# Involution block and top-two mixture-of-experts feed-forward with layer norms and residuals

A Trainium2 kernel in raw Bass, and a series of changes to it. Each change is traced through the code, then its result is given.

The image is handled in seven chunks of eight rows, and each engine walks the same list of beats, 64 to a chunk. The sync queue loads units of four rows, stores their normalized form into the padded DRAM tensor `xpad`, and reloads it as windows in two channel halves. The tensor engine turns and reduces the units, builds involution kernels in `kg_bank`, and applies the copies held in `kb` to the windows in `win`; the vector engine masks the products and adds them into `t_row`. A second normalization, gating and the experts follow, with routed rows for the first six chunks and a dense expert phase for the last. Everything is ordered by counting semaphores such as `xn_ready`, `xn_out`, `kg_done`, `kb_act`, `main_done` and `const_loaded`.

## The inputs

The reference program's inputs, by name, type and shape:

~~~text
x: float32 [4, 56, 56, 128]
L0_conv_w_reduce: float32 [128, 32]
L0_conv_gamma: float32 [32]
L0_conv_beta: float32 [32]
L0_conv_mean: float32 [32]
L0_conv_var: float32 [32]
L0_conv_w_span: float32 [32, 784]
L0_conv_b_span: float32 [784]
L0_ffn_gate_w: float32 [128, 8]
L0_ffn_gate_b: float32 [8]
L0_ffn_W1: float32 [8, 128, 256]
L0_ffn_b1: float32 [8, 256]
L0_ffn_W2: float32 [8, 256, 128]
L0_ffn_b2: float32 [8, 128]
~~~

## The kernel

This version passes the check below. Parts that the changes do not touch are left out, as marked.

~~~python
from contextlib import ExitStack
import concourse.bass as bass
from concourse import mybir
F32 = mybir.dt.float32
F32R = mybir.dt.float32r
U32 = mybir.dt.uint32
I32 = mybir.dt.int32
ALU = mybir.AluOpType
ACT = mybir.ActivationFunctionType
AX = mybir.AxisListType
def metaformer_kernel(nc, x, w_reduce, gamma, beta, mean, var, w_span, b_span,
                      gate_w, gate_b, W1, b1, W2, b2, out):
    B, H, W, C = x.shape
    CR = w_reduce.shape[1]
    E = gate_w.shape[1]
    HID = W1.shape[2]
    K = 7
    G = w_span.shape[1] // (K * K)
    assert B == 4 and H == 56 and W == 56 and C == 128 and CR == 32 and HID == 256 and E == 8 and G == 16
    LN1_EPS, LN2_EPS, BN_EPS = 1e-6, 1e-5, 1e-3
    NC = H // 8
    PW = W // 8
    STRIPS = 4
    PATCHES = STRIPS * B * PW
    WIN = 14 * 8
    T = 2 * W
    COLS = STRIPS * B
    QUADS = 4
    STEPS = STRIPS * QUADS
    UNITS = H // 4
    KR = 3 * CR + 2
    IMG = 57 + WIN
    GSLOTS = 6
    POS = 16
    WSLOTS = 5
    HALF = B * PW * 64
    ROWS = H + 6
    NT = (2 * T * COLS) // 128 + E - 1
    XROWS = NT * 128
    ROW = HID + HID + 2 + C
    SLOTS = NT + 1
    LAST = NC - 1
    UNIT = [(g, e) for g in range(4) for e in range(E)]
    BIAS_AT = 4
    BEATS = 16 * QUADS
    START = 40
    VISITS = (0, 1, 2, 4, 6, 8, 10, 12, 14)
    PAIRS = (NT + 1) // 2
    SCATTER = (10, 35)
    GATHER = (43, 62)
    def part(m, count, total):
        return -(-m * total // count)
    def visit(beat):
        n, o = divmod(beat - BEATS - START, BEATS)
        if not 0 <= n < LAST or beat % 16 not in VISITS:
            return None
        return n, sum(1 for b in range(o) if (START + b) % 16 in VISITS)
    def pair_turned(n, i):
        if i == SLOTS - 1:
            return (n + 1, 0) if n + 1 < LAST else None
        return (n, i // 2 + 1) if i % 2 == 0 and i // 2 + 1 < PAIRS else None
    MIX_LAG = 3
    def rows_moved(o, span):
        lo, hi = span
        if not lo <= o < hi:
            return range(0)
        return range(part(o - lo, hi - lo, 2 * COLS), part(o - lo + 1, hi - lo, 2 * COLS))
    TURN = [11, 20, 29, 38]
    REDUCE = [b + 3 for b in TURN]
    ctx = ExitStack()
    with ctx:
        def sb(name, shape, dt=F32):
            return ctx.enter_context(nc.sbuf_tensor(name, shape, dt))
        def bank(name):
            return ctx.enter_context(nc.psum_tensor(name, [128, 512], F32))
        def sem(name):
            return ctx.enter_context(nc.semaphore(name))
        xpad = nc.dram_tensor("xpad", [2, 14, ROWS, B * PW * 64], F32, kind="Internal").ap()
        xrows = [nc.dram_tensor(f"xrows{i}", [XROWS, C], F32, kind="Internal").ap() for i in range(2)]
        yrows = [nc.dram_tensor(f"yrows{i}", [XROWS, C], F32, kind="Internal").ap() for i in range(2)]
# ... lines 81 to 166 left out
        kg = ctx.enter_context(nc.psum_tensor("kg", [128, 1024], F32))
# ... lines 168 to 196 left out
        pow1_done = sem("pow1_done")
        rstd1_ready = sem("rstd1_ready")
        xn_ready = sem("xn_ready")
        ln2_step = sem("ln2_step")
        ve2_ready = sem("ve2_ready")
        pow2_done = sem("pow2_done")
        rstd2_ready = sem("rstd2_ready")
        tn_ready = sem("tn_ready")
        xt_done = sem("xt_done")
        xnT_ready = sem("xnT_ready")
        feat_done = sem("feat_done")
        feat_read = sem("feat_read")
        feat_ready = sem("feat_ready")
        kg_done = sem("kg_done")
        kb_act = sem("kb_act")
        main_done = sem("main_done")
        conv_ready = sem("conv_ready")
        back_done = sem("back_done")
        t_added = sem("t_added")
        tnt_done = sem("tnt_done")
        tnT_ready = sem("tnT_ready")
        gate_done = sem("gate_done")
        logits_read = sem("logits_read")
        max_ready = sem("max_ready")
        ex_ready = sem("ex_ready")
        soft_step = sem("soft_step")
        rank_done = sem("rank_done")
        rank_read = sem("rank_read")
        pos_ready = sem("pos_ready")
        xt_pairs = sem("xt_pairs")
        xT_ready = sem("xT_ready")
# ... lines 228 to 244 left out
        SOFT = 31
        CONST = 11 + 2 * E
# ... lines 247 to 249 left out
        block = ctx.enter_context(nc.Block())
        def cols(tile, lo, count):
            return tile[:, lo * C:(lo + count) * C].rearrange("p (k c) -> p k c", c=C)
        def by_col(tile):
            return tile[:, :].rearrange("p (k e) -> p k e", e=E)
        def h_at(i):
            return hy_bank[i % 3]
        def turned_at(i):
            return hy_bank[i % 3][:, HID:2 * HID]
        def y_at(i):
            return hy_bank[i % 3][:, HID:HID + C]
        def xT_at(p):
            return xT[:, (p % 2) * 256:(p % 2 + 1) * 256]
        def hT_at(n, i):
            return hT[(NT * n + i) % 2]
        def staged_at(n, i):
            return staged[(NT * n + i) % 4]
        def bank_read(n, i):
            return NT * n + (max(i - 2, 0) if i else -1)
        def window_no(n, half, s):
            return 8 * n + 4 * half + s
        GROUPS = (NT + 3) // 4
        def tnT_at(n, g):
            return conv[g - 2] if n == LAST and g >= 2 else tnT[g % 2]
        def dense_h_bank(u, f):
            return (kg_bank[f], (e_bank, back)[f])[u % 2]
        def expert_cols(e, lo, count):
            return table[:, e * ROW + lo:e * ROW + lo + count]
        def unit_rows(u):
            if u in (2, 3):
                return t_row[2][:, (u - 2) * 8 * C:(u - 1) * 8 * C]
            return xs[u % 2][:, :]
        def unit_cols(u, lo, count):
            return unit_rows(u)[:, lo * C:(lo + count) * C].rearrange("p (k c) -> p k c", c=C)
        def early_set2(u):
            return u in (1, 3)
        def feat_bank(k):
            return back if k < 4 and k % 2 else misc
        def xnT_at(k):
            return conv[0] if k < 4 and k % 2 else xnT
        def r_lin_at(k):
            return conv[1] if k < 4 and k % 2 else r_lin
        def xn_written(eng, u, half):
            eng.wait_ge(xn_out[half][u % 4], 16 * 14 * (u // 4 + 1))
        ZEROS = [8, 6]
        def zero_borders(eng, half, sides=(0, 1)):
            if half == 0 and 0 in sides:
                for row in (0, ROWS - 3):
                    eng.dma_start(xpad[:, :, row:row + 3, :].rearrange("h j r f -> (h j) r f"),
                                  zeros[0:28, 0:B * PW * 64].unsqueeze(1).to_broadcast([28, 3, B * PW * 64])) \
                        .then_inc(zeros_out[0], 16)
            for side in sides:
                pw, j0 = ((0, 0), (PW - 1, 11))[side]
                for j in range(j0, j0 + 3):
                    to = xpad[half, j, 3:3 + H, :].rearrange("r (b p c) -> r b p c", b=B, p=PW)[:, :, pw, :]
                    eng.dma_start(to, zeros[0:H, 0:B * 64].rearrange("p (b c) -> p b c", b=B)) \
                        .then_inc(zeros_out[half], 16)
        @block.sync
        def _(sp):
            def load_x(u):
# ... lines 310 to 314 left out
                for hh in range(2):
                    for r in range(2):
                        row = 4 * u + 2 * hh + r
                        sp.dma_start(unit_cols(u, 4 * r, 4)[hh * W:(hh + 1) * W],
                                     x[:, row, :, :].rearrange("b w c -> w b c")).then_inc(x_loaded[u % 4], 16)
            def put_xn(u, halves=(0, 1)):
                sp.wait_ge(xn_ready, u + 1)
                for half in halves:
                    for hh in range(2):
                        for pw in range(PW):
                            w0, w1 = max(0, 8 * pw - 3), min(W, 8 * pw + 11)
                            row = 4 * u + 2 * hh + 3
                            j0 = w0 + 3 - 8 * pw
                            to = xpad[half, j0:j0 + w1 - w0, row:row + 2, :]
                            to = to.rearrange("j r (b p c) -> j (r b) p c", b=B, p=PW)[:, :, pw, :]
                            sp.dma_start(to, unit_cols(u, 0, 8)[hh * W + w0:hh * W + w1, :, half * 64:half * 64 + 64]) \
                                .then_inc(xn_out[half][u % 4], 16)
            def load_window(n, half, s):
                k = window_no(n, half, s)
                old = k - WSLOTS
                if old >= 0:
                    n0, m = divmod(old, 8)
                    sp.wait_ge(main_done, STEPS * n0 + 8 * (m // 4) + 4 + m % 4 + 1)
                last = min(UNITS - 1, (4 * n + s + 2) // 2)
                for u in (last - 1, last):
                    if u >= 0:
                        xn_written(sp, u, half)
                if n == 0:
                    for h in range(half + 1):
                        sp.wait_ge(zeros_out[h], 16 * ZEROS[h])
                row = 8 * n + 2 * s
                sp.dma_start(win[k % WSLOTS][:, :],
                             xpad[half, :, row:row + 8, :].rearrange("j r f -> j (r f)")) \
                    .then_inc(win_loaded[k % WSLOTS], 16)
            def load_t(n):
                if n >= 3:
                    sp.wait_ge(out_stored[n % 3], 16 * 8 * (n // 3))
                if n == 2:
                    sp.wait_ge(xt_done, 2 * 4)
                    for u in (2, 3):
                        for half in range(2):
                            xn_written(sp, u, half)
                for a in range(2):
                    for s in range(STRIPS):
                        sp.dma_start(cols(t_row[n % 3], 4 * s, 4)[a * W:(a + 1) * W],
                                     x[:, 8 * n + 2 * s + a, :, :].rearrange("b w c -> w b c")) \
                            .then_inc(t_loaded[n % 3], 16)
            def store_strip(n, s):
                for a in range(2):
                    sp.dma_start(out[:, 8 * n + 2 * s + a, :, :].rearrange("b w c -> w b c"),
                                 cols(t_row[n % 3], 4 * s, 4)[a * W:(a + 1) * W]).then_inc(out_stored[n % 3], 16)
            def store_out(n):
                sp.wait_ge(mixed, 2 * COLS * (n + 1))
                for s in range(STRIPS):
                    store_strip(n, s)
# ... lines 370 to 380 left out
            def store_rows(n, g):
                k = GROUPS * n + g
                have = min(4, NT - 4 * g)
                sp.wait_ge(y_out, NT * n + 4 * g + have)
                sp.dma_start(yrows[n % 2][4 * g * 128:(4 * g + have) * 128, :].rearrange("(i p) c -> p i c", p=128),
                             yo[k % 2][:, 0:have * C].rearrange("p (i c) -> p i c", c=C)).then_inc(y_stored[k % 2], 16)
            def zero_rows():
                for i in range(2):
                    rows = xrows[i].rearrange("(p k) c -> p (k c)", p=T)
                    for lo in range(0, XROWS // T, COLS):
                        hi = min(XROWS // T, lo + COLS)
                        sp.dma_start(rows[:, lo * C:hi * C], zeros[:, 0:(hi - lo) * C]).then_inc(rows_zero, 16)
            def load_experts(part_):
                tab = table[:, :].rearrange("p (e k) -> p e k", e=E)
# ... lines 395 to 407 left out
            load_x(1)
            sp.dma_start(wred3[:, :].rearrange("p (a d) -> p a d", a=3),
                         w_reduce.unsqueeze(1).to_broadcast([128, 3, CR])).then_inc(const_loaded, 16)
            for a in range(3):
                sp.dma_start(wk_raw[a * CR:(a + 1) * CR, :], w_span).then_inc(span_loaded, 16)
            sp.dma_start(wk_raw[3 * CR:KR, :], b_span.partition_broadcast(2)).then_inc(span_loaded, 16)
            load_x(2)
            load_x(3)
            sp.wait_ge(zeros_set, 1)
            zero_borders(sp, 0, (1,))
            put_xn(0, (0,))
            put_xn(1, (0,))
            load_window(0, 0, 0)
            load_window(0, 0, 1)
            put_xn(2, (0,))
            load_window(0, 0, 2)
            load_window(0, 0, 3)
            load_t(0)
            sp.dma_start(gate_sb[:, :], gate_w).then_inc(const_loaded, 16)
            sp.dma_start(gate_bias[:, :], gate_b.partition_broadcast(T)).then_inc(const_loaded, 16)
            zero_borders(sp, 1)
            for u in range(3):
                put_xn(u, (1,))
            for beat in range(BEATS * (NC + 1)):
                n, o = divmod(beat, BEATS)
                if n < NC:
                    if o == 0:
                        load_window(n, 1, 0)
                    if o == 8 and 2 * n + 3 < UNITS:
                        put_xn(2 * n + 3)
                    if o in (18, 20, 22):
                        load_window(n, 1, (o - 16) // 2)
                    if o == 21 and 2 * n + 4 < UNITS:
                        load_x(2 * n + 4)
                    if o == 24 and n + 1 < NC:
                        load_window(n + 1, 0, 0)
                    if n == 0 and o in (26, 30, 34, 38):
                        load_experts((o - 26) // 4)
                    if n == 0 and o == 27:
                        zero_rows()
                    if o == 45 and 2 * n + 4 < UNITS:
                        put_xn(2 * n + 4)
                    if o == 39 and 2 * n + 5 < UNITS:
                        load_x(2 * n + 5)
                    if o in (50, 52, 54) and n + 1 < NC:
# ... lines 453 to 481 left out
        def _(pool):
# ... lines 483 to 534 left out
            def keep_pace(beat):
                Q, j = divmod(beat, 16)
                if j % 2 and Q + 1 < QUADS * NC:
                    pool.wait_ge(kg_done, 16 * (Q + 1) + j + 1)
            def gather(n, i):
                c, k = divmod(i, 2)
# ... lines 541 to 578 left out
        def _(act):
            for v, a in enumerate((gamma, beta, mean, var)):
                with nc.allow_non_contiguous_dma(reason="384 values, once"):
                    for i in range(3):
                        act.dma_start(bn_in[i * CR:(i + 1) * CR, v:v + 1], a.unsqueeze(1)).then_inc(bn_loaded, 16)
            def apply1(u, lo=0, hi=8):
                if lo == 0:
                    act.wait_ge(rstd1_ready, u + 1)
# ... lines 587 to 590 left out
                if hi == 8:
                    ins.then_inc(xn_ready, 1)
            def take_xnT(k):
                act.wait_ge(xt_done, k + 1)
                if k >= 8:
                    act.wait_ge(gate_done, 4 * (k // 4 - 1))
                if k >= 4:
                    act.wait_ge(feat_done, k)
                elif k >= 2:
                    act.wait_ge(feat_done, k - 1)
                act.activation(xnT_at(k)[:, :], feat_bank(k)[:, 0:4 * T], ACT.Copy).then_inc(xnT_ready, 1)
            def features(k):
                u, r = divmod(k, 2)
                n = u // 2
                act.wait_ge(feat_done, k + 1)
                if n >= 2:
                    act.wait_ge(kg_done, 64 * (n - 1))
                if k >= 4:
                    act.wait_ge(feat_ready, k)
                elif k >= 2:
                    act.wait_ge(feat_ready, k - 1)
                at = slice((u % 2) * 8 * T + r * 4 * T, (u % 2) * 8 * T + (r + 1) * 4 * T)
                act.activation(rT[n % 2][0:3 * CR, at], feat_bank(k)[0:3 * CR, 0:4 * T], ACT.Relu,
                               bias=bn_bias[:, :], scale=bn_scale[:, :]).then_inc(feat_read, 1)
                act.activation(r_lin_at(k)[2 * CR:3 * CR, :], feat_bank(k)[2 * CR:3 * CR, 0:4 * T], ACT.Relu,
                               bias=bn_bias[2 * CR:3 * CR, :], scale=bn_scale[2 * CR:3 * CR, :]).then_inc(feat_read, 1)
            def take_kernels(Q, p):
                g = 4 * Q + p // 2
                act.wait_ge(kg_done, 16 * Q + 2 * p + 2)
                if g >= GSLOTS:
                    act.wait_ge(main_done, 4 * ((g - GSLOTS) // 4 + 1))
                lo = ((g % GSLOTS) * POS + 8 * (p % 2)) * PATCHES
                act.activation(kb[:, lo:lo + 8 * PATCHES].rearrange("p (h k) -> p h k", h=2),
                               kg[0:WIN, :].rearrange("p (h k) -> p h k", h=2)[:, :, 0:4 * PATCHES], ACT.Copy) \
                    .then_inc(kb_act, 1)
            def apply2(n, g):
                hf = g // 2
# ... lines 628 to 634 left out
                for k in range(4 * g, 4 * g + 4):
                    ins = act.activation(tn[:, k * C:(k + 1) * C], t_row[n % 3][:, k * C:(k + 1) * C], ACT.Identity,
                                         bias=nb2[:, k - 8 * hf:k - 8 * hf + 1], scale=rs2[:, k - 8 * hf:k - 8 * hf + 1])
                ins.then_inc(tn_ready, 1)
            def take_tnT(n, g):
                k = 4 * n + g
# ... lines 641 to 649 left out
            def exps(n):
                act.wait_ge(max_ready, n + 1)
                act.activation(ex[:, :], dl[:, :], ACT.Exp).then_inc(ex_ready, 1)
            def take_pair(n, p):
# ... lines 654 to 658 left out
                at = turned_at(2 * p - 2 if p else SLOTS - 1)
                act.activation(xT_at(p)[:, 0:have * 128], at[:, 0:have * 128], ACT.Copy).then_inc(xT_ready, 1)
            def gelus(n, i):
                m = NT * n + i
# ... lines 663 to 665 left out
                for f in range(2):
                    ins = act.activation(hT_at(n, i)[:, f * 128:(f + 1) * 128], h_at(i)[:, f * 128:(f + 1) * 128], ACT.Gelu,
                                         bias=staged_at(n, i)[:, 2 * HID + f:2 * HID + f + 1])
                ins.then_inc(gelu_done, 1)
            def expert_visit(n, i):
                if i < NT:
                    gelus(n, i)
                if pair_turned(n, i):
                    take_pair(*pair_turned(n, i))
            act.wait_ge(zeros_set, 1)
            zero_borders(act, 0, (0,))
            act.wait_ge(pool_const, 1)
            act.activation(xnT[:, 0:1], minus_half[:, 0:1], ACT.Copy)
            apply1(0)
            apply1(1)
            take_xnT(0)
            take_xnT(1)
            act.wait_ge(bn_ready, 2)
            features(0)
            apply1(2, 0, 4)
            take_xnT(2)
            features(1)
            apply1(2, 4, 8)
            take_xnT(3)
            features(2)
            features(3)
            for p in range(8):
                take_kernels(0, p)
            for beat in range(BEATS * (NC + 1)):
                n, o = divmod(beat, BEATS)
                Q, j = divmod(beat, 16)
                live = n < NC
                if live and Q + 1 < QUADS * NC and j % 2:
                    take_kernels(Q + 1, j // 2)
                if beat == BEATS + START - 1:
                    take_pair(0, 0)
                if visit(beat):
                    expert_visit(*visit(beat))
                if live:
                    for k in range(4):
                        if o == TURN[k] and 2 * n + 2 + k // 2 < UNITS:
                            take_xnT(2 * (2 * n + 2) + k)
                        if o == REDUCE[k] and 2 * n + 2 + k // 2 < UNITS:
                            features(2 * (2 * n + 2) + k)
                    if o in (1, 3, 5, 7) and 2 * n + 3 < UNITS:
                        apply1(2 * n + 3, o - 1, o + 1)
                    if o in (37, 39, 41, 43) and 2 * n + 4 < UNITS:
# ... lines 713 to 727 left out
            for u, (g, e) in enumerate(UNIT):
# ... lines 729 to 731 left out
                for f in range(2):
                    ins = act.activation(dense_hT[u % 2][:, f * 4 * T:(f + 1) * 4 * T], dense_h_bank(u, f)[:, 0:4 * T],
                                         ACT.Gelu, bias=expert_cols(e, 2 * HID + f, 1))
                ins.then_inc(dense_gelu, 1)
        @block.vector
        def _(dve):
            def moments(src, st, both_, diff, nm, vi, sq, ve, eps, count, step, ready, parts):
                if 0 in parts:
                    for k in range(8):
                        ins = dve.bn_stats(st[:, 6 * k:6 * k + 6], src[:, k, :])
                    ins.then_inc(step, 1)
                if 1 not in parts:
                    return
# ... lines 745 to 756 left out
            def moments1(u, parts=(0, 1)):
                if 0 in parts:
                    dve.wait_ge(x_loaded[u % 4], 64 * (u // 4 + 1))
                if u >= 4:
                    dve.wait_ge(rstd1_ready, u)
                elif u >= 2:
                    dve.wait_ge(rstd1_ready, u - 1)
                tiles = (st2, both2, diff2, nm2, vi2, sq2, ve2) if early_set2(u) else (st1, both1, diff1, nm1, vi1, sq1, ve1)
                moments(unit_cols(u, 0, 8), *tiles, LN1_EPS, u, ln1_step, ve1_ready, parts)
            def moments2(v, parts):
                n, hf = divmod(v, 2)
                dve.wait_ge(t_added, 2 * (QUADS * n + 3) + hf + 1)
                if v:
                    dve.wait_ge(rstd2_ready, v)
                else:
                    dve.wait_ge(rstd1_ready, 4)
                moments(cols(t_row[n % 3], 8 * hf, 8), st2, both2, diff2, nm2, vi2, sq2, ve2, LN2_EPS, v, ln2_step,
                        ve2_ready, parts)
            def take_conv(t):
                Q = t // STRIPS
                turn = 2 if Q % 3 == 1 else 0
                dve.wait_ge(main_done, t + 1)
                if t >= 2:
                    dve.wait_ge(back_done, t - 1)
                nc.vector.tensor_tensor(conv[t % 2][:, :].rearrange("p (g k) -> p g k", g=4),
                                        e_bank[:, 0:4 * T].rearrange("p (g k) -> p g k", g=4),
                                        group_mask[:, turn:turn + 4].unsqueeze(2).to_broadcast([128, 4, T]),
                                        ALU.mult).then_inc(conv_ready, 1)
            def add_back(Q, hf):
                n, q = divmod(Q, QUADS)
                dve.wait_ge(back_done, 4 * Q + (2 * hf + 2 if q else 4))
                if q == 0 and hf == 0:
                    dve.wait_ge(t_loaded[n % 3], 16 * 8 * (n // 3 + 1))
                to = cols(t_row[n % 3], 8 * hf, 8)[:, :, 32 * q:32 * q + 32]
                nc.vector.tensor_tensor(to, to, back[0:T, hf * 256:hf * 256 + 256].rearrange("p (k c) -> p k c", c=32),
                                        ALU.add).then_inc(t_added, 1)
            def feat_lo(k):
                dve.wait_ge(feat_read, 2 * k + 2)
                u, r = divmod(k, 2)
                at = slice((u % 2) * 8 * T + r * 4 * T, (u % 2) * 8 * T + (r + 1) * 4 * T)
                low = rT[(u // 2) % 2][2 * CR:3 * CR, at]
                nc.vector.tensor_tensor(low, r_lin_at(k)[2 * CR:3 * CR, :], low.bitcast(F32), ALU.subtract) \
                    .then_inc(feat_ready, 1)
            def logits(v):
                n, hf = divmod(v, 2)
                dve.wait_ge(gate_done, 2 * v + 2)
                nc.vector.tensor_tensor(by_col(lg)[:, 8 * hf:8 * hf + 8, :],
                                        misc[0:T, 448:512].rearrange("p (k e) -> p k e", e=E),
                                        gate_bias[:, :].unsqueeze(1).to_broadcast([T, 8, E]), ALU.add) \
                    .then_inc(logits_read, 1)
            def spread(tile):
                return tile[:, :].unsqueeze(2).to_broadcast([T, COLS, E])
            def by_expert(tile):
                return tile[:, :].rearrange("p (e k) -> p e k", e=E)
            ramp_b = ramp[:, :].unsqueeze(1).to_broadcast([T, COLS, E])
            def soft_max(n):
                dve.wait_ge(logits_read, 2 * n + 2)
                dve.tensor_reduce(mx[:, :], by_col(lg), AX.X, ALU.max).then_inc(soft_step, 1)
                dve.wait_ge(soft_step, SOFT * n + 1)
                nc.vector.tensor_tensor(by_col(dl), by_col(lg), spread(mx), ALU.subtract).then_inc(max_ready, 1)
# ... lines 817 to 862 left out
            def take_gates_T():
                dve.wait_ge(gates_turned, 1)
                dve.tensor_copy(gates_T[:, :], misc[0:4 * E, 0:4 * T]).then_inc(gates_T_ready, 1)
            def dense_add(u):
# ... lines 867 to 874 left out
                for k in range(4):
                    c = 4 * g + k
                    to = t_row[LAST % 3][:, c * C:(c + 1) * C]
                    ins = dve.scalar_tensor_tensor(out=to, in0=hy_bank[u % 3][0:T, k * C:(k + 1) * C],
                                                   scalar=ex2[:, c * E + e:c * E + e + 1], in1=to,
                                                   op0=ALU.mult, op1=ALU.add)
                ins.then_inc(dense_added, 1)
            def add_bias(g):
                dve.wait_ge(dense_bias, g + 1)
                dve.wait_ge(dense_added, E * g + BIAS_AT + 1)
                to = t_row[LAST % 3][:, 4 * g * C:4 * (g + 1) * C]
                nc.vector.tensor_tensor(to, to, misc[0:T, 0:4 * C], ALU.add).then_inc(bias_added, 1)
            def ranks(n):
                s0 = SOFT * n
# ... lines 889 to 939 left out
            def stage(n, i):
# ... lines 941 to 945 left out
                at = dve.value_load(te[n % 2][0:1, i:i + 1], min_val=0, max_val=(E - 1) * ROW)
                dve.tensor_copy(staged_at(n, i)[:, :], table[:, bass.ds(at, ROW)]).then_inc(weights_in, 1)
            def put_y(n, i):
                m = NT * n + i
# ... lines 950 to 968 left out
            def expert_visit(n, i):
                if i:
                    put_y(n, i - 1)
                    if i + 3 < NT:
                        stage(n, i + 3)
                if i >= SLOTS - 4 and n + 1 < LAST:
                    stage(n + 1, i - SLOTS + 4)
            dve.memset(zeros[:, :], 0.0).then_inc(zeros_set, 1)
            dve.memset(wk[:, :].bitcast(F32), 0.0).then_inc(wk_zero, 1)
            moments1(0)
            dve.wait_ge(bn_loaded, 16 * 12)
# ... lines 980 to 996 left out
            for g in range(G):
                ins = dve.tensor_copy(image[:, g], raw[:, g])
            ins.then_inc(wk_step, 1)
            dve.tensor_reduce(group_mask[:, 0:4], ident[:, :].rearrange("p (b g c) -> p g b c", b=4, g=4),
                              AX.XY, ALU.add).then_inc(wk_step, 1)
            dve.wait_ge(wk_step, 3)
            dve.tensor_copy(group_mask[:, 4:6], group_mask[:, 0:2])
            dve.memset(lo_rows[CR:2 * CR, :], 1.0).then_inc(wk_step, 1)
            dve.wait_ge(wk_step, 4)
            for g in range(G):
                ins = dve.tensor_scalar(hi[:, g], image[:, g].bitcast(F32), lo_rows[:, 0:1], None, ALU.mult)
            ins.then_inc(wk_step, 1)
            feat_lo(0)
            dve.wait_ge(wk_step, 5)
            for g in range(G):
                ins = nc.vector.tensor_tensor(image[:, g], raw[:, g], hi[:, g], ALU.subtract)
            ins.then_inc(wk_step, 1)
            feat_lo(1)
            feat_lo(2)
            feat_lo(3)
            moments1(3)
            for beat in range(BEATS * (NC + 1)):
                n, o = divmod(beat, BEATS)
                Q, j = divmod(beat, 16)
                live = n < NC
                if beat == BEATS + START - 2:
                    dve.wait_ge(expert_loaded, 16 * 6)
                    for i in range(4):
                        stage(0, i)
                if j == 0 and visit(beat):
                    expert_visit(*visit(beat))
                if live and j in ((12, 14) if o < 16 else (4, 8)):
                    add_back(Q, int(j in (8, 14)))
                if live and j in (0, 2, 4, 6):
                    take_conv(4 * Q + j // 2)
                if j and visit(beat):
                    expert_visit(*visit(beat))
                if live:
                    for k in range(4):
                        if o == REDUCE[k] + 2 and 2 * n + 2 + k // 2 < UNITS:
                            feat_lo(2 * (2 * n + 2) + k)
                    if o in (26, 27) and 2 * n + 4 < UNITS:
# ... lines 1039 to 1083 left out
        def _(pe):
# ... lines 1085 to 1093 left out
            def turn_xn(k):
                u, r = divmod(k, 2)
                pe.wait_ge(xn_ready, u + 1)
                if k >= 4:
                    misc_free()
                elif k >= 2:
                    pe.wait_ge(feat_read, 2 * (k - 1))
                for i in range(4):
                    mm = pe.transpose(feat_bank(k)[:, i * T:(i + 1) * T], unit_cols(u, 4 * r + i, 1)[:, 0, :], row_ident)
                mm.then_inc(xt_done, 1)
            def reduce_channels(k):
                pe.wait_ge(xnT_ready, k + 1)
                pe.matmul(feat_bank(k)[0:3 * CR, 0:4 * T], wred3[:, :], xnT_at(k)[:, :], start=True, stop=True).then_inc(feat_done, 1)
                count["reduce"] += 1
            def kernels(Q, j):
                n, q = divmod(Q, QUADS)
                pair = 8 * Q + j // 2
                g, a, b4 = 4 * q + j // 4, (j // 2) % 2, 4 * (j % 2)
                if j == 0 and q == 0:
                    pe.wait_ge(feat_ready, 4 * n + 4)
                if j % 2 == 0 and pair:
                    pe.wait_ge(kb_act, pair)
                r = rT[n % 2][:, :].rearrange("p (u r k b) -> p u r k b", u=2, r=2, b=8)[:, :, a, :, :]
                for i in range(4):
                    at = g * IMG + 57 - 8 * (b4 + i) - a
                    mm = pe.matmul(kg_bank[j % 2][0:WIN, i * PATCHES:(i + 1) * PATCHES], wk[:, at:at + WIN],
                                   r[:, :, :, b4 + i], start=True, stop=True, skip_group_check=True)
                mm.then_inc(kg_done, 1)
            def apply_wait(t):
                n, o = divmod(t, STEPS)
                Q, s = divmod(t, STRIPS)
                q = Q % QUADS
                if s == 0:
                    pe.wait_ge(kb_act, 8 * (Q + 1))
                k = window_no(n, q // 2, s)
                if q % 2 == 0:
                    pe.wait_ge(win_loaded[k % WSLOTS], 16 * (k // WSLOTS + 1))
                if t:
                    pe.wait_ge(conv_ready, t)
            def apply(t, pw):
                n, o = divmod(t, STEPS)
                Q, s = divmod(t, STRIPS)
                q = Q % QUADS
                w = win[window_no(n, q // 2, s) % WSLOTS]
                first = (4 * Q) % GSLOTS
                for b in range(B):
                    p = (s // 2) * 56 + b * 14 + (s % 2) * 7 + pw
                    if Q % 3 == 1:
                        rhs = kb[:, :].rearrange("p (o g i k) -> p o g i k", o=3, g=2, i=POS)[:, 0:3:2, :, :, p]
                        rhs = rhs.rearrange("p o g i -> p o (g i)")
                    else:
                        rhs = kb[:, first * POS * PATCHES:(first + 4) * POS * PATCHES]
                        rhs = rhs.rearrange("p (i k) -> p i k", k=PATCHES)[:, :, p]
                    to = e_bank[32 * b:32 * b + 32, 0:4 * T]
                    to = to.rearrange("p (g a w c) -> p g a w c", g=4, a=2, c=8)[:, :, :, pw, :]
                    at = (b * PW + pw) * 64 + (q % 2) * 32
                    mm = pe.matmul(to, w[:, at:at + 32], rhs, start=True, stop=True, skip_group_check=True)
                if pw == PW - 1:
                    mm.then_inc(main_done, 1)
            def turn_back(t):
                Q, s = divmod(t, STRIPS)
# ... lines 1155 to 1159 left out
                for x_ in range(4):
                    mm = pe.matmul(back[0:T, s * 128:(s + 1) * 128], conv[t % 2][:, x_ * T:(x_ + 1) * T], ident[:, :],
                                   is_transpose=True, start=(x_ == 0), stop=(x_ == 3), skip_group_check=True)
                mm.then_inc(back_done, 1)
            def turn_tn(n, g):
                k = 4 * n + g
                pe.wait_ge(tn_ready, 4 * n + g + 1)
                misc_free()
                if k:
                    pe.wait_ge(tnT_ready, k)
                if g % 2:
                    pe.wait_ge(gate_done, k)
                for i in range(4):
                    mm = pe.transpose(misc[:, i * T:(i + 1) * T], tn[:, (4 * g + i) * C:(4 * g + i + 1) * C], row_ident)
                mm.then_inc(tnt_done, 1)
            def gate(n, g):
                k = 4 * n + g
                pe.wait_ge(tnT_ready, k + 1)
                for i in range(4):
                    at = 448 + ((g % 2) * 4 + i) * E
                    mm = pe.matmul(misc[0:T, at:at + E], tnT_at(n, g)[:, i * T:(i + 1) * T], gate_sb[:, :],
                                   start=True, stop=True, skip_group_check=True)
                mm.then_inc(gate_done, 1)
                if g % 2:
                    count["half"] += 1
            def rank(n):
                pe.wait_ge(soft_step, SOFT * n + 18)
                misc_free()
                last = cum[:, COLS - 1:E * COLS:COLS]
                pe.matmul(misc[0:T, 448:456], before[:, :], last, start=True, stop=True, skip_group_check=True)
                pe.matmul(misc[0:T, 456:464], ones[:, :], last, start=True, stop=True, skip_group_check=True) \
                    .then_inc(rank_done, 1)
                count["rank"] += 1
            def bank_free(n, i):
                if bank_read(n, i) > 0:
                    pe.wait_ge(y_out, bank_read(n, i))
            def turn_pair(n, p, i):
# ... lines 1197 to 1200 left out
                for h in range(min(2, NT - 2 * p)):
                    at = (2 * (p % 2) + h) * C
                    mm = pe.transpose(turned_at(i)[:, h * 128:(h + 1) * 128], xin[k % 2][:, at:at + C], ident[:, :])
                mm.then_inc(xt_pairs, 1)
            def first_product(n, i):
                m = NT * n + i
# ... lines 1207 to 1209 left out
                for f in range(2):
                    mm = pe.matmul(h_at(i)[:, f * 128:(f + 1) * 128], staged_at(n, i)[:, f * 128:(f + 1) * 128],
                                   xT_at(i // 2)[:, at:at + 128], start=True, stop=True, skip_group_check=True)
                mm.then_inc(h_done, 1)
            def second_product(n, i):
                m = NT * n + i
# ... lines 1216 to 1218 left out
                for f in range(2):
                    mm = pe.matmul(y_at(i), hT_at(n, i)[:, f * 128:(f + 1) * 128],
                                   staged_at(n, i)[:, HID + f * C:HID + (f + 1) * C], start=(f == 0), stop=(f == 1),
                                   skip_group_check=True)
                mm.then_inc(y_done, 1)
            def expert_visit(n, i):
                bank_free(n, i)
# ... lines 1226 to 1231 left out
                if i == NT and pair_turned(n, i):
                    turn_pair(*pair_turned(n, i), i)
            pe.wait_ge(pool_const, CONST)
            pe.wait_ge(const_loaded, 16)
            turn_xn(0)
            turn_xn(1)
            reduce_channels(0)
            reduce_channels(1)
            turn_xn(2)
            reduce_channels(2)
            turn_xn(3)
            reduce_channels(3)
            pe.wait_ge(wk_step, 6)
            for j in range(16):
                kernels(0, j)
            pe.wait_ge(const_loaded, 16 * 3)
            for beat in range(BEATS * (NC + 1)):
                n, o = divmod(beat, BEATS)
                Q, j = divmod(beat, 16)
                live = n < NC
                more = Q + 1 < QUADS * NC
                if j == 0 and visit(beat):
                    expert_visit(*visit(beat))
                if live:
                    if j in (2, 4, 6, 8):
                        turn_back(4 * Q + j // 2 - 1)
                    if j < 8 and j % 2 == 0:
                        apply_wait(4 * Q + j // 2)
                        for pw in range(PW):
                            apply(4 * Q + j // 2, pw)
                    if more and j % 2:
# ... lines 1263 to 1291 left out
            def turn_gates():
                pe.wait_ge(dense_gates, 1)
                misc_free()
                for g in range(4):
                    mm = pe.transpose(misc[0:4 * E, g * T:(g + 1) * T], ex2[:, 4 * g * E:4 * (g + 1) * E], row_ident)
                mm.then_inc(gates_turned, 1)
            def dense_first(u):
                g, e = UNIT[u]
                if u >= 2:
                    pe.wait_ge(dense_gelu, u - 1)
                for f in range(2):
                    mm = pe.matmul(dense_h_bank(u, f)[:, 0:4 * T], expert_cols(e, f * 128, 128), tnT_at(LAST, g)[:, :],
                                   start=True, stop=True, skip_group_check=True)
                mm.then_inc(dense_h, 1)
            def dense_second(u):
                e = UNIT[u][1]
# ... lines 1308 to 1310 left out
                for k in range(4):
                    for f in range(2):
                        at = f * 4 * T + k * T
                        mm = pe.matmul(hy_bank[u % 3][0:T, k * C:(k + 1) * C], dense_hT[u % 2][:, at:at + T],
                                       expert_cols(e, HID + f * C, C), start=(f == 0), stop=(f == 1),
                                       skip_group_check=True)
                mm.then_inc(dense_y, 1)
            def bias_product(g):
                if g == 0:
                    pe.wait_ge(blocks_loaded, 16 * 4)
                    pe.wait_ge(gates_T_ready, 1)
                else:
                    pe.wait_ge(bias_added, g)
                pe.matmul(misc[0:T, 0:4 * C], gates_T[:, g * T:(g + 1) * T], b2_blocks[:, :],
                          start=True, stop=True, skip_group_check=True).then_inc(dense_bias, 1)
            pe.wait_ge(tnT_ready, 4 * NC)
            pe.wait_ge(kb_act, 8 * QUADS * NC)
            pe.wait_ge(conv_ready, STEPS * NC)
            pe.wait_ge(t_added, 2 * QUADS * NC)
            pe.wait_ge(y_out, NT * LAST)
            for u in range(len(UNIT)):
                dense_first(u)
                if u:
                    dense_second(u - 1)
                if u == 1:
                    turn_gates()
                if UNIT[u][1] == BIAS_AT:
                    bias_product(UNIT[u][0])
            dense_second(len(UNIT) - 1)
_INS = ['x', 'L0_conv_w_reduce', 'L0_conv_gamma', 'L0_conv_beta', 'L0_conv_mean', 'L0_conv_var', 'L0_conv_w_span',
        'L0_conv_b_span', 'L0_ffn_gate_w', 'L0_ffn_gate_b', 'L0_ffn_W1', 'L0_ffn_b1', 'L0_ffn_W2', 'L0_ffn_b2']
_OUTS = [((4, 56, 56, 128), 'float32')]
def kernel(**inputs):
# ... lines 1344 to 1349 left out
    for name in _INS:
        a = _np.ascontiguousarray(inputs[name])
        arrays[f"in_{name}_dram"] = a
        args.append(nc.dram_tensor(f"in_{name}_dram", a.shape, _mybir.dt.from_np(a.dtype), kind="ExternalInput").ap())
    for i, (shape, dtype) in enumerate(_OUTS):
        dt = _mybir.dt.from_np(_np.dtype(dtype))
        args.append(nc.dram_tensor(f"out_{i}_dram", shape, dt, kind="ExternalOutput").ap())
# ... lines 1357 to 1361 left out
~~~

## The check

Each version is built for the chip and then run in the instruction-level simulator with its race detector on. The run must end, and the outputs must be finite and agree with the reference within bounds. A version can fail by a data race (a PSUM bank conflict among them), a semaphore race, a deadlock, NaN or inf, wrong values, a read of memory that it has not written, or a refusal by the build. The simulator fills memory that was never written with NaN and refuses most reads of bytes that still belong to an earlier tile.

## Change 1, to the kernel above

This one passes the check and is taken as given; a later change starts from it.

~~~diff
--- before.py
+++ after.py
@@ -1244,7 +1244,6 @@
             pe.wait_ge(wk_step, 6)
             for j in range(16):
                 kernels(0, j)
-            pe.wait_ge(const_loaded, 16 * 3)
             for beat in range(BEATS * (NC + 1)):
                 n, o = divmod(beat, BEATS)
                 Q, j = divmod(beat, 16)
@@ -1324,7 +1323,7 @@
                 pe.matmul(misc[0:T, 0:4 * C], gates_T[:, g * T:(g + 1) * T], b2_blocks[:, :],
                           start=True, stop=True, skip_group_check=True).then_inc(dense_bias, 1)
             pe.wait_ge(tnT_ready, 4 * NC)
-            pe.wait_ge(kb_act, 8 * QUADS * NC)
+            pe.wait_ge(kb_act, 8 * QUADS * NC - 4)
             pe.wait_ge(conv_ready, STEPS * NC)
             pe.wait_ge(t_added, 2 * QUADS * NC)
             pe.wait_ge(y_out, NT * LAST)
~~~

## Change 2, on top of change 1

~~~diff
--- before.py
+++ after.py
@@ -209,6 +209,7 @@
         feat_ready = sem("feat_ready")
         kg_done = sem("kg_done")
         kb_act = sem("kb_act")
+        kb_dve = sem("kb_dve")
         main_done = sem("main_done")
         conv_ready = sem("conv_ready")
         back_done = sem("back_done")
@@ -433,7 +434,7 @@
                 if n < NC:
                     if o == 0:
                         load_window(n, 1, 0)
-                    if o == 8 and 2 * n + 3 < UNITS:
+                    if o == (8 if n else 23) and 2 * n + 3 < UNITS:
                         put_xn(2 * n + 3)
                     if o in (18, 20, 22):
                         load_window(n, 1, (o - 16) // 2)
@@ -689,7 +690,7 @@
             take_xnT(3)
             features(2)
             features(3)
-            for p in range(8):
+            for p in range(0, 8, 2):
                 take_kernels(0, p)
             for beat in range(BEATS * (NC + 1)):
                 n, o = divmod(beat, BEATS)
@@ -782,6 +783,12 @@
                                         e_bank[:, 0:4 * T].rearrange("p (g k) -> p g k", g=4),
                                         group_mask[:, turn:turn + 4].unsqueeze(2).to_broadcast([128, 4, T]),
                                         ALU.mult).then_inc(conv_ready, 1)
+            def take_kernels(p):
+                dve.wait_ge(kg_done, 2 * p + 2)
+                for h in range(2):
+                    lo = ((p // 2) * POS + 8 * (p % 2) + 4 * h) * PATCHES
+                    ins = dve.tensor_copy(kb[:, lo:lo + 4 * PATCHES], hy_bank[h][0:WIN, 0:4 * PATCHES])
+                ins.then_inc(kb_dve, 1)
             def add_back(Q, hf):
                 n, q = divmod(Q, QUADS)
                 dve.wait_ge(back_done, 4 * Q + (2 * hf + 2 if q else 4))
@@ -1015,6 +1022,8 @@
             feat_lo(2)
             feat_lo(3)
             moments1(3)
+            for p in range(1, 8, 2):
+                take_kernels(p)
             for beat in range(BEATS * (NC + 1)):
                 n, o = divmod(beat, BEATS)
                 Q, j = divmod(beat, 16)
@@ -1111,12 +1120,15 @@
                 g, a, b4 = 4 * q + j // 4, (j // 2) % 2, 4 * (j % 2)
                 if j == 0 and q == 0:
                     pe.wait_ge(feat_ready, 4 * n + 4)
-                if j % 2 == 0 and pair:
-                    pe.wait_ge(kb_act, pair)
+                if j % 2 == 0 and Q:
+                    pe.wait_ge(kb_act, pair - 4)
+                elif j % 2 == 0 and pair >= 2:
+                    pe.wait_ge(kb_dve if pair % 2 else kb_act, pair // 2)
+                to = hy_bank[j % 2] if Q == 0 and pair % 2 else kg_bank[j % 2]
                 r = rT[n % 2][:, :].rearrange("p (u r k b) -> p u r k b", u=2, r=2, b=8)[:, :, a, :, :]
                 for i in range(4):
                     at = g * IMG + 57 - 8 * (b4 + i) - a
-                    mm = pe.matmul(kg_bank[j % 2][0:WIN, i * PATCHES:(i + 1) * PATCHES], wk[:, at:at + WIN],
+                    mm = pe.matmul(to[0:WIN, i * PATCHES:(i + 1) * PATCHES], wk[:, at:at + WIN],
                                    r[:, :, :, b4 + i], start=True, stop=True, skip_group_check=True)
                 mm.then_inc(kg_done, 1)
             def apply_wait(t):
@@ -1124,7 +1136,9 @@
                 Q, s = divmod(t, STRIPS)
                 q = Q % QUADS
                 if s == 0:
-                    pe.wait_ge(kb_act, 8 * (Q + 1))
+                    pe.wait_ge(kb_act, 8 * (Q + 1) - 4)
+                    if Q == 0:
+                        pe.wait_ge(kb_dve, 4)
                 k = window_no(n, q // 2, s)
                 if q % 2 == 0:
                     pe.wait_ge(win_loaded[k % WSLOTS], 16 * (k // WSLOTS + 1))
@@ -1174,6 +1188,8 @@
                 mm.then_inc(tnt_done, 1)
             def gate(n, g):
                 k = 4 * n + g
+                if k == 0:
+                    pe.wait_ge(const_loaded, 16 * 3)
                 pe.wait_ge(tnT_ready, k + 1)
                 for i in range(4):
                     at = 448 + ((g % 2) * 4 + i) * E
~~~

The change sends the odd first-quad pairs through `hy_bank` to a vector-engine `take_kernels` counted by `kb_dve`, delays `put_xn(3)` to beat 23 and makes the first `gate` wait on `const_loaded`. Two things are to be checked: whether the `kb_act` and `kb_dve` counts cover every bank reuse and every read of `kb`, and whether `put_xn(3)` is issued before any sync-queue wait that needs it.

The scalar engine now copies pairs 0, 2, 4 and 6 of quad 0 and all eight pairs of each later quad. Before a pair of `Q >= 1`, `pair - 4` copies are due, and `kernels` waits for exactly that. In quad 0, pairs 2, 4 and 6 wait for `kb_act` at 1, 2 and 3 before rewriting `kg_bank`; pairs 3, 5 and 7 wait for `kb_dve` at 1, 2 and 3 before rewriting `hy_bank`. Each vector copy waits for `kg_done` at `2 * p + 2` and fills the columns the scalar copy would fill. `apply_wait` asks for `kb_act` at `8 * (Q + 1) - 4`, and for `kb_dve` at 4 in quad 0, ahead of the expert products that reuse `hy_bank`. The total is 4 + 27 × 8 = 220, the dense wait.

`load_window(0, half, s)` computes `last` as 1, 1, 2, 2, so chunk 0 needs units 0 to 2 only. Its `main_done` waits at beats 18, 20 and 22 concern quads 0 and 1, which read half-0 windows. `load_x(4)` at beat 21 refills `xs[0]`, which held unit 0. Among the window loads, unit 3 is first needed by `load_window(1, 0, 0)` at beat 24, after `put_xn(3)` at beat 23.

Verdict: it passes the check.

Result: the version passed the check.

## Change 3, to the kernel above

~~~diff
--- before.py
+++ after.py
@@ -1174,6 +1174,8 @@
                 mm.then_inc(tnt_done, 1)
             def gate(n, g):
                 k = 4 * n + g
+                if k == 0:
+                    pe.wait_ge(const_loaded, 16 * 3)
                 pe.wait_ge(tnT_ready, k + 1)
                 for i in range(4):
                     at = 448 + ((g % 2) * 4 + i) * E
@@ -1244,7 +1246,6 @@
             pe.wait_ge(wk_step, 6)
             for j in range(16):
                 kernels(0, j)
-            pe.wait_ge(const_loaded, 16 * 3)
             for beat in range(BEATS * (NC + 1)):
                 n, o = divmod(beat, BEATS)
                 Q, j = divmod(beat, 16)
~~~

The change moves the tensor engine's wait for `const_loaded` at 48 from ahead of the beat loop into `gate`, where it runs only for `k == 0`. Two things are to be checked: whether every tensor-engine read of `gate_sb` comes after that wait in program order, and whether `logits` has its read of `gate_bias` ordered after the load through `gate_done`.

`gate` holds the only printed read of `gate_sb`, and its new lines test `k == 0` ahead of the matmuls. `turn_tn(0, 1)` carries `if g % 2:` and `pe.wait_ge(gate_done, k)`, so one gate must have run before group 1 is turned, and only group 0 is there for it to read. The call with `k == 0` is therefore the first. `const_loaded` is raised by three transfers, `wred3`, `gate_sb` and `gate_bias`, 16 each. The Trainium skill's page "DMA: Bandwidth & Descriptors" states that only the full count means the data has landed, so 48 covers all three.

`logits(v)` waits for `gate_done` at `2 * v + 2`, never less than 2. Each count is attached to the last matmul of a gate, and those matmuls stand behind the wait at 48, so the vector engine reads `gate_bias` after its load.

The wait can also be met. The sync queue issues both gate loads before its beat loop, and its waits up to there use only tensor-engine work such as `turn_xn` and `reduce_channels`, ahead of the tensor engine's own loop.

Verdict: it passes the check.

Result: the version passed the check.

## Change 4, on top of change 2

~~~diff
--- before.py
+++ after.py
@@ -421,14 +421,15 @@
             load_window(0, 0, 0)
             load_window(0, 0, 1)
             put_xn(2, (0,))
+            zero_borders(sp, 1)
             load_window(0, 0, 2)
             load_window(0, 0, 3)
+            put_xn(0, (1,))
+            put_xn(1, (1,))
             load_t(0)
+            put_xn(2, (1,))
             sp.dma_start(gate_sb[:, :], gate_w).then_inc(const_loaded, 16)
             sp.dma_start(gate_bias[:, :], gate_b.partition_broadcast(T)).then_inc(const_loaded, 16)
-            zero_borders(sp, 1)
-            for u in range(3):
-                put_xn(u, (1,))
             for beat in range(BEATS * (NC + 1)):
                 n, o = divmod(beat, BEATS)
                 if n < NC:
~~~

The change issues `zero_borders(sp, 1)` and the half-1 `put_xn` stores earlier in the sync queue, among the first window loads and `load_t(0)`. Two things are to be checked: whether each wait in the reordered sync queue can be met without a transfer queued behind it, and whether each half-1 `load_window` is ordered after all the `xpad` writes it reads, by `zeros_out` and `xn_out`.

`zero_borders(sp, 1)` contains no wait, and `zeros_set` was awaited above it. `load_window(0, 0, 2)` and `load_window(0, 0, 3)` wait for half-0 stores of units 1 and 2 and for `zeros_out[0]` at 128; the sync queue's share of these is issued earlier and the scalar queue supplies the other five border transfers. The moved `put_xn` calls ask for `xn_ready` at 1, 2 and 3, values already passed by the half-0 calls, and `load_t(0)` waits for nothing. No wait looks to a transfer behind it.

`load_window(0, 1, 0)` still stands at beat 0. It waits for `xn_out[1][0]` and `xn_out[1][1]` at 224, which is 2 × 7 transfers of 16 per unit, and for `zeros_out[1]` at 96, the six transfers of `zero_borders(sp, 1)`. It also waits for `zeros_out[0]`, whose row borders span both halves. Strips 2 and 3 add unit 2, and their rows of unit 0 are covered by the wait already passed on the same queue. Within a patch the moved stores and borders write disjoint `j` ranges, so their new mutual order changes no byte.

Verdict: it passes the check.

Result: the version passed the check.
